# A change to a kernel

A Trainium2 kernel in raw Bass. Each change is traced through the code before it is run; then its result is given, and at the end why.

## The inputs

From the reference program:

~~~python
kernel_name = 'mk_xattn_ffn_d1_seqx_r8_6a6c9f'
~~~

The reference program's inputs, by name, type and shape:

~~~text
x: float32 [16, 256, 128]
ctx_1024: float32 [16, 1601, 128]
mask_BxS2_ik0: int32 [16, 1601]
L0_xattn_Wq: float32 [128, 128]
L0_xattn_bq: float32 [128]
L0_xattn_Wk: float32 [128, 128]
L0_xattn_bk: float32 [128]
L0_xattn_Wv: float32 [128, 128]
L0_xattn_bv: float32 [128]
L0_ffn_norm_scale: float32 [128]
L0_ffn_w_router: float32 [8, 128]
L0_ffn_w_up: float32 [8, 512, 128]
L0_ffn_w_down: float32 [8, 128, 256]
~~~

## The kernel

This version passes the check below. Parts that the changes do not touch are left out, as marked.

~~~python
from contextlib import ExitStack
import concourse.bass as bass
from concourse import mybir
F32 = mybir.dt.float32
F32R = mybir.dt.float32r
I32 = mybir.dt.int32
U32 = mybir.dt.uint32
ALU = mybir.AluOpType
ACT = mybir.ActivationFunctionType
AX = mybir.AxisListType
P = 128
LN_EPS = 1e-5
# ... lines 13 to 16 left out
BANK = 512
def wait(eng, sem, value):
    if not isinstance(value, int) or value > 0:
        eng.wait_ge(sem, value)
def xattn_moe(nc, x, ctx_rows, ctx_cols, mask, wq_t, wk_t, wv, bq, bk, bv, norm_scale, w_router_t,
              w_up_t, w_down_t, out):
    B, SQ, D = x.shape
    SK = ctx_rows.shape[1]
    E, _, H2 = w_up_t.shape
    H = H2 // 2
    QT = SQ // P
    UNITS = B * QT
    SCORE_CHUNKS = 4
# ... lines 30 to 37 left out
    SCALE = float(D) ** -0.5
    assert D == P and QT == 2 and B % 2 == 0 and B >= 6 and GROUPS == 4 and CW <= BANK and TAIL < P and HC == 2 and E == 8
    PAIRS = B // 2
    RING = 4
    TOP_K = 2
    FIRST_UNITS = UNITS * 3 // 4
    PHASES = 2
    NB = TOP_K * UNITS + E - 1
    FULL = TOP_K * FIRST_UNITS - E + 1
    COVERED = FULL + 2 * (E - 1) + 1
    SEGMENTS = 3 * E
    REGION = (UNITS + 1) * P
    ROWS = E * REGION + (E - 1) * P
    W = D + 2
    KEPT = 8
    FILLS = 2 * E - 1
    XR = 12
# ... lines 55 to 68 stand in the diff
    out_tiles = out.rearrange("b (p t) d -> p b t d", t=QT)
    rows_in = nc.dram_tensor("rows_in", [ROWS, W], F32, kind="Internal").ap()
    parts = nc.dram_tensor("parts", [TOP_K * TOK + FILLS * P, D], F32, kind="Internal").ap()
    part_tiles = parts[0:TOP_K * TOK].rearrange("(p u c) d -> p u c d", p=P, c=TOP_K)
    mbias_dram = nc.dram_tensor("mbias_dram", [B, SK], F32, kind="Internal").ap()
    st = ExitStack()
    with st:
        def sb(name, shape, dt=F32):
            return st.enter_context(nc.sbuf_tensor(name, shape, dt))
        def sem(name):
            return st.enter_context(nc.semaphore(name))
        wqt_sb = sb("wqt_sb", [P, D])
        wqk_sb = sb("wqk_sb", [P, D])
        side_sb = sb("side_sb", [P, 1])
        wqbk_rows = sb("wqbk_rows", [P, D + 1])
        xn1_wqbk = sb("xn1_wqbk", [P, QT, D + 1])
# ... lines 85 to 101 left out
        x_in = sb("x_in", [P, 2, QT, D])
        xn1 = sb("xn1", [P, 2, QT, D + 1])
# ... lines 104 to 111 left out
        qbk = sb("qbk", [P, 2, QT])
        st1 = sb("st1", [P, QT, 6])
        mv1 = sb("mv1", [P, QT, 2])
        ve1 = sb("ve1", [P, QT])
        rstd1 = sb("rstd1", [P, QT])
        attention = sb("attention", [P, max(SKE + 2 * SK + KT * P, ROOM * TOP_K * D)])
# ... lines 118 to 146 left out
        hot = sb("hot", [P, TOP_K, UNITS, E])
        both = sb("both", [P, UNITS, E], F32R)
        seen = sb("seen", [P, UNITS + 1, E], F32R)
        kept = sb("kept", [P, KEPT, TOP_K, W])
        base_all = sb("base_all", [P, UNITS, D])
        place = sb("place", [P, TOP_K, UNITS], I32)
        spot_k = sb("spot_k", [P, TOP_K, 2, E])
        place_f = sb("place_f", [P, TOP_K, 2])
        ones = sb("ones", [P, P])
        before = sb("before", [P, P])
# ... lines 157 to 160 left out
        limit_i = sb("limit_i", [P, E, UNITS], I32)
        limit = sb("limit", [P, E, UNITS])
        regions_i = sb("regions_i", [P, SEGMENTS + 1], I32)
        regions = sb("regions", [P, SEGMENTS + 1])
        count_i = sb("count_i", [P, NB], I32)
        count_f = sb("count_f", [P, NB])
        filled = sb("filled", [P, E, UNITS])
        reached = sb("reached", [P, 3, E])
        segments = sb("segments", [P, SEGMENTS])
        starts = sb("starts", [P, SEGMENTS + 1])
        begins = sb("begins", [P, SEGMENTS + 1])
        offsets = sb("offsets", [P, SEGMENTS + 1])
        jump = sb("jump", [P, SEGMENTS])
        past = sb("past", [P, max(FULL * E, (NB - FULL) * SEGMENTS)])
        turns = sb("turns", [P, FULL])
        owner_f = sb("owner_f", [P, FULL])
        start_f = sb("start_f", [P, FULL])
        ends_f = sb("ends_f", [P, PHASES, E])
        row_end = sb("row_end", [P, E], I32)
# ... lines 180 to 187 stand in the diff
        got = attention[:, 0:ROOM * TOP_K * D].rearrange("p (u c d) -> p u c d", u=ROOM, c=TOP_K)
        ps = st.enter_context(nc.psum_tensor("ps", [P, 8, BANK], F32))
        ps_scores = ps[:, 0:SCORE_CHUNKS, 0:CW]
        ps_turn = ps[:, 4:6, :]
        ps_o = ps[:, 6, :]
        ps_misc = ps[:, 7, :]
        RANK = 384
        s_consts_qk = sem("query_key_consts_loaded")
        s_consts = sem("other_consts_loaded")
        s_wdn = sem("down_weights_loaded")
        s_wup = sem("up_weights_loaded")
        s_wup_high = sem("up_weights_high")
        s_wup_low = sem("up_weights_low")
# ... lines 201 to 210 left out
        s_stored = sem("stored")
# ... lines 212 to 215 left out
        s_got = [sem(f"parts_loaded{n}") for n in range(UNITS // CH)]
# ... lines 217 to 237 left out
        s_up = sem("up_ready")
# ... lines 239 to 247 left out
        s_xt_high = sem("block_turned_high")
# ... lines 249 to 276 left out
        s_lg = sem("logits_read")
        s_top = sem("top_ready")
        s_sd = sem("sdiff_ready")
        s_topf = sem("top_f_ready")
        s_den = sem("den_ready")
        s_w1 = sem("gate1_ready")
        s_gates = sem("gates_ready")
        s_sg = sem("sg_ready")
        s_h = sem("h_ready")
        s_y2 = sem("block_result_ready")
        s_plan = sem("dispatch_step")
        s_place = sem("places_ready")
        s_hot = sem("choices_marked")
        s_spot = sem("spots_marked")
        s_summed = sem("spots_summed")
        s_owner = sem("owners_ready")
        s_part = sem("choices_summed")
        s_final = sem("result_ready")
        block = st.enter_context(nc.Block())
        def is_unit(u):
            return not isinstance(u, int) or 0 <= u < UNITS
        def is_block(m):
            return not isinstance(m, int) or 0 <= m < NB
        def run(eng, slot, before_steps, step):
            for u in range(UNITS - 1):
                slot(u // 4, u % 4)
            before_steps()
            for m in range(NB + 3):
                step(m)
# ... lines 306 to 311 stand in the diff
        @block.sync
        def _(sp):
            def load_x(b):
                wait(sp, s_xn1, b - 1)
                wait(sp, s_xb, b - 1)
                sp.dma_start(x_in[:, b % 2], x_tiles[b]).then_inc(s_x[b % 2], 16)
            def load_columns(b):
                wait(sp, s_ctxt_low, b)
                sp.dma_start(ctxt_in[:], ctx_cols[b]).then_inc(s_ctxt, 16)
            def load_mask_bias(b):
                if b == 1:
                    sp.wait_ge(s_mstore, 16)
                wait(sp, s_max, QT * (b - 1))
                sp.dma_start(mbias[:, b % 2, 0:SK], mbias_dram[b].partition_broadcast(P)).then_inc(s_mbias[b % 2], 16)
            def load_rows(b):
                wait(sp, s_pv, QT * (b - 1))
# ... lines 328 to 330 left out
            def load_expert(e):
                wait(sp, s_wup_low, e)
                sp.dma_start(wup_in[:].unsqueeze(1), w_up_t[bass.ds(e, 1)].rearrange("e d h -> d e h")).then_inc(s_wup, 16)
# ... lines 334 to 345 left out
                sp.dma_start(dst, src).then_inc(s_consts, 16)
            for b in range(1, B):
                load_columns(b)
                load_mask_bias(b)
                if b + 1 < B:
                    load_x(b + 1)
                load_rows(b)
                if b % 2 == 1:
                    load_expert(b // 2)
            end_regs = [sp.alloc_register(f"row_end{e}") for e in range(E)]
            start_regs = [sp.alloc_register(f"start_row{k}") for k in range(CH)]
            def fill_rest():
                sp.wait_ge(s_filler, 2)
                sp.dma_start(rows_in[E * REGION:ROWS].rearrange("(n p) w -> p n w", p=P), filler[:, E:FILLS]).then_inc(s_fill, 16)
            def fill_end(e):
                if e == 0:
                    sp.wait_ge(s_owner, 2)
                    sp.load(end_regs, row_end[0:1])
                row = sp.snap(end_regs[e], min_val=0, max_val=E * REGION - P)
                sp.dma_start(rows_in[bass.ds(row, P)], filler[:, e]).then_inc(s_fill, 16)
            def scattered(units):
                for r in range(KEPT):
                    sp.wait_ge(s_scat[r], 16 * TOP_K * len(range(r, units, KEPT)))
            def load_block(m):
                k = m % CH
                if m == 0:
                    sp.wait_ge(s_owner, 1)
                    scattered(FIRST_UNITS)
                if m == FULL:
                    sp.wait_ge(s_fill, 16 * (E + 1))
                    scattered(UNITS)
                if k == 0 or m == FULL:
                    n = min(CH - k, (FULL if m < FULL else NB) - m)
                    sp.load(start_regs[k:k + n], start_row[0:1, m:m + n])
                sent(sp, m - XR)
                row = sp.snap(start_regs[k], min_val=0, max_val=ROWS - P)
                sp.dma_start(blk_x[:, m % XR], rows_in[bass.ds(row, P)]).then_inc(s_blk[m % XR], 16)
            def load_parts(u, n):
                done = COVERED if u < FIRST_UNITS else NB
                if u in (0, FIRST_UNITS):
                    for m in range(done - XR, done):
                        sent(sp, m)
                if u == 0:
                    sp.wait_ge(s_exp, UNITS)
# ... lines 390 to 414 stand in the diff
        def _(pool):
            def make_xb(i, j):
                b = 2 * i + j
                pool.wait_ge(s_x[j], 16 * (i + 1))
                wait(pool, s_base, QT * (b - 1))
                wait(pool, s_xn2, QT * (b - 1))
                for t in range(QT):
                    last = pool.tensor_tensor(x1[:, 2 * j + t], x_in[:, j, t], bv_rows[:], ALU.add)
                last.then_inc(s_xb, 1)
            def rstd_of_x(i, j):
                pool.wait_ge(s_ve1, 2 * i + j + 1)
                wait(pool, s_xn1, 2 * i + j)
                pool.tensor_tensor(rstd1[:], ve1[:], minus_half[:], ALU.pow).then_inc(s_rs1, 1)
            def coefficients(i, k):
                u = 4 * i + k
                if is_unit(u - 1):
# ... lines 431 to 437 left out
                    pool.tensor_tensor(shift2[:, j], rstd2[:, j], minus_mean[:].broadcast_to([P, 2]), ALU.mult)
                    pool.tensor_tensor(scale2[:, j], rstd2[:, j, 0:1], ones[:, 0:1], ALU.add).then_inc(s_coef, 1)
            def count_batch(b):
                at = 2 * b
                us = slice(2 * b, 2 * b + 2)
                pool.wait_ge(s_hot, 2 * b + 2)
                pool.tensor_tensor(both[:, us], hot[:, 0, us], hot[:, 1, us], ALU.add).then_inc(s_both, 1)
                pool.wait_ge(s_both, b + 1)
                for n in range(2):
                    wait(pool, s_seen, 2 * b + n)
                    pool.tensor_tensor(seen[:, at + n + 1], seen[:, at + n].bitcast(F32), both[:, 2 * b + n].bitcast(F32),
                                       ALU.add).then_inc(s_seen, 1)
            def name_results(b):
                r = 2 * b % KEPT
                pool.wait_ge(s_xn2, 2 * b + 2)
                pool.iota(kept[:, r:r + 2, :, D].bitcast(I32), pattern=[[TOP_K, 2], [1, TOP_K]], base=2 * b * TOP_K,
                          channel_multiplier=TOP_K * UNITS).then_inc(s_ids, 1)
# ... lines 455 to 480 left out
            pool.memset(ones[:], 1.0).then_inc(s_tables, 1)
            pool.iota(count_i[:], pattern=[[1, NB]], base=0, channel_multiplier=0).then_inc(s_tables, 1)
            pool.iota(region_i[:], pattern=[[REGION // P, E]], base=0, channel_multiplier=0).then_inc(s_tables, 1)
            pool.iota(limit_i[:], pattern=[[REGION, E], [P, UNITS]], base=0, channel_multiplier=0).then_inc(s_tables, 1)
            pool.iota(regions_i[:, 0:SEGMENTS], pattern=[[0, 3], [REGION, E]], base=0,
                      channel_multiplier=0).then_inc(s_tables, 1)
            pool.iota(regions_i[:, SEGMENTS:SEGMENTS + 1], pattern=[[0, 1]], base=E * REGION,
                      channel_multiplier=0).then_inc(s_tables, 1)
            pool.memset(starts[:], 0.0).then_inc(s_tables, 1)
            pool.memset(begins[:], 0.0).then_inc(s_tables, 1)
# ... lines 491 to 494 left out
            pool.affine_select(out=before[:], in_=ones[:], compare_op=ALU.is_gt, fill=0.0, base=0,
                               pattern=[[1, P]], channel_multiplier=-1).then_inc(s_tables, 1)
            pool.tensor_copy(count_f[:], count_i[:]).then_inc(s_tables, 1)
            pool.tensor_copy(ones_r[:], ones[:]).then_inc(s_tables, 1)
            pool.tensor_copy(seen[:, 0], region_i[:]).then_inc(s_tables, 1)
            pool.tensor_copy(limit[:], limit_i[:]).then_inc(s_tables, 1)
            pool.tensor_copy(regions[:], regions_i[:]).then_inc(s_tables, 1)
# ... lines 502 to 506 left out
            def slot(u):
# ... lines 508 to 529 left out
            for u in range(UNITS - 1):
                slot(u)
            for u, m in enumerate(LATE_SLOTS):
                if m < 3:
                    slot(UNITS - 1 + u)
            for m in range(NB):
                if m + 3 in LATE_SLOTS:
                    slot(UNITS - 1 + LATE_SLOTS.index(m + 3))
                if m + 2 == LATE_SLOTS[3]:
                    for n in range(TOP_K + 1):
                        scatter(TOP_K * (UNITS - 4) + 1 + n)
                if m == LAST_RANK:
                    for n in range(2 * TOP_K):
                        scatter(TOP_K * (UNITS - 2) + n)
                send_result(m)
        @block.scalar
        def _(act):
            act.wait_ge(s_pool, 3)
            act.activation(warm[:], minus_half[:, 0:1], ACT.Exp)
            def prep_xt(i, j):
# ... lines 550 to 552 left out
                act.activation(xt_sb[:], ps_misc[:, 0:SQ], ACT.Copy).then_inc(s_xtc, 1)
            def norm_unit(u):
# ... lines 555 to 557 left out
                act.activation(kept[:, u % KEPT, :, 0:D], x1[:, u % RING:u % RING + 1].broadcast_to([P, TOP_K, D]),
                               ACT.Identity, bias=shift2[:, u % 2, 1:2], scale=rstd2[:, u % 2, 1:2]).then_inc(s_xn2, 1)
            def add_skip(u):
                act.activation(base_all[:, u], x1[:, u % RING], ACT.Identity, bias=shift2[:, u % 2, 0:1],
# ... lines 562 to 571 left out
            def copy_turned_row(u):
                act.wait_ge(s_rt, u + 1)
                wait(act, s_logits, u - 1)
                act.activation(xnt[:, u % 2], ps_misc[:, 0:P], ACT.Copy).then_inc(s_rtc, 1)
            def copy_probs_t(u, g):
# ... lines 577 to 579 left out
                act.activation(probs_t[:, g * BANK:(g + 1) * BANK], ps_turn[:, g % 2], ACT.Copy).then_inc(s_pt_act, 1)
            def copy_o(u):
                act.wait_ge(s_pv, u + 1)
                wait(act, s_attn, u - 1)
                act.activation(o_t[:, u % 2], ps_o[:, 0:P], ACT.Copy).then_inc(s_ot, 1)
# ... lines 585 to 630 left out
            def slot(i, k):
                (even_slot, odd_slot)[k % 2](i, k)
            def split_ctxt(i, j):
                b = 2 * i + j
                act.wait_ge(s_ctxt, 16 * (b + 1))
                wait(act, s_scores, QT * (b - 1))
                act.activation(ctxt_high[:, j, 0:SK], ctxt_in[:], ACT.Copy).then_inc(s_ctxt_high, 1)
            def split_up_weights(e):
                act.wait_ge(s_wup, 16 * (e + 1))
                if e == 0:
                    act.wait_ge(s_consts, N_CONSTS)
                act.activation(wup_high[:, bass.ds(e, 1)], wup_in[:].unsqueeze(1), ACT.Copy,
                               scale=norm_col[:]).then_inc(s_wup_high, 1)
            prep_xt(0, 0)
            split_ctxt(0, 0)
            act.wait_ge(s_mrows, 1)
            act.dma_start(mbias_dram, mbias_rows).then_inc(s_mstore, 16)
            exp_unit(0, 0)
# ... lines 649 to 663 stand in the diff
                    act.activation(hid_t[:, m % 2], ps[:, 4 + m % 2, 0:HC * P], ACT.Copy).then_inc(s_htc, 1)
                if is_block(m - 3):
                    n = m - 3
                    act.wait_ge(s_down, n + 1)
# ... lines 668 to 674 stand in the diff
                dve.memset(spare[:, n:n + 1], 0.0)
            def ln1_stats(i, j):
                dve.wait_ge(s_x[j], 16 * (i + 1))
                for t in range(QT):
                    last = dve.bn_stats(st1[:, t], x_in[:, j, t])
                last.then_inc(s_st1, 1)
            def ln1_moments(i, j):
                dve.wait_ge(s_st1, 2 * i + j + 1)
                take_waits(0)
                for t in range(QT):
                    last = dve.bn_aggr(mv1[:, t], st1[:, t])
                last.then_inc(s_mv1, 1)
            def ln1_var(i, j):
                dve.wait_ge(s_mv1, 2 * i + j + 1)
                dve.tensor_scalar(ve1[:], mv1[:, :, 1], LN_EPS, None, ALU.add).then_inc(s_ve1, 1)
            def ln1_norm(i, j):
# ... lines 691 to 693 left out
                for t in range(QT):
                    last = dve.tensor_scalar(xn1[:, j, t, 0:D], x_in[:, j, t], mv1[:, t, 0:1], rstd1[:, t:t + 1],
                                             ALU.subtract, ALU.mult)
                last.then_inc(s_xn1, 1)
            def gt_first(i, j):
                b = 2 * i + j
                dve.wait_ge(s_gt, b + 1)
                wait(dve, s_scores, QT * (b - 1))
                dve.tensor_scalar(gt_high[:, j], ps_misc[:, 0:SQ], side_sb[:, 0:1], None, ALU.add).then_inc(s_gth, 1)
            def gt_second(i, j):
                b = 2 * i + j
                dve.wait_ge(s_gth, b + 1)
                dve.scalar_tensor_tensor(gt_low[:, j], ps_misc[:, 0:SQ], side_sb[:, 0:1], gt_high[:, j].bitcast(F32),
                                         ALU.add, ALU.subtract).then_inc(s_gtc, 1)
            def query_bias(i, j):
                b = 2 * i + j
                dve.wait_ge(s_xn1, b + 1)
                wait(dve, s_ebias, QT * (b - 1))
                take_waits(5)
                for t in range(QT):
                    last = dve.tensor_tensor_reduce(out=xn1_wqbk[:, t], in0=xn1[:, j, t], in1=wqbk_rows[:], scale=1.0, scalar=0.0,
                                                    op0=ALU.mult, op1=ALU.add, accum_out=qbk[:, j, t:t + 1])
                last.then_inc(s_qbk, 1)
            def maximum(i, k):
# ... lines 718 to 723 left out
                dve.tensor_tensor_reduce(out=scores.rearrange("p (c w) -> p c w", c=SCORE_CHUNKS), in0=ps_scores,
                                         in1=mbias[:, j].rearrange("p (c w) -> p c w", c=SCORE_CHUNKS), scale=1.0,
                                         scalar=LOWEST, op0=ALU.add, op1=ALU.max,
                                         accum_out=smax[:, k:k + 1]).then_inc(s_max, 1)
            def bias_sum(i, k):
# ... lines 729 to 732 left out
                dve.tensor_scalar(smax2[:, k:k + 1], smax[:, k:k + 1], qbk[:, j, k % 2:k % 2 + 1], -SCALE, ALU.add,
                                  ALU.mult).then_inc(s_max2, 1)
            def bias(i, k):
                u = 4 * i + k
                dve.wait_ge(s_max2, u + 1)
                dve.scalar_tensor_tensor(ebias[:, k:k + 1], qbk[:, k // 2, k % 2:k % 2 + 1], SCALE, smax2[:, k:k + 1],
                                         ALU.mult, ALU.add).then_inc(s_ebias, 1)
# ... lines 740 to 744 left out
            def post(i, kk):
# ... lines 746 to 750 left out
                dve.scalar_tensor_tensor(x1[:, r], ps_o[:, 0:D], rsum[:, r:r + 1], x1[:, r], ALU.mult,
                                         ALU.add).then_inc(s_x1, 1)
# ... lines 753 to 761 left out
            def ln2_var(i, kk):
# ... lines 763 to 767 left out
                dve.scalar_tensor_tensor(ve2[:], ve_mul[:], mv2[:, 1:2], ve_add[:], ALU.mult, ALU.add).then_inc(s_ve2, 1)
                wait(dve, s_coef, u)
                dve.tensor_scalar(minus_mean[:], mv2[:, 0:1], -1.0, None, ALU.mult).then_inc(s_mm, 1)
# ... lines 771 to 778 left out
            def best_difference(i, kk):
                wait(dve, s_e2, 4 * i + kk)
                dve.tensor_tensor(sdiff[:], top[:, 1:2], top[:, 0:1], ALU.subtract).then_inc(s_sd, 1)
# ... lines 782 to 786 left out
            def gates_sum(i, kk):
                dve.wait_ge(s_e2, 4 * i + kk + 1)
                dve.tensor_scalar(den[:], e2[:, kk % 2], 1.0, None, ALU.add).then_inc(s_den, 1)
            def gates_hot(i, kk):
                u = 4 * i + kk
                dve.wait_ge(s_topf, u + 1)
                dve.tensor_tensor(hot[:, :, u], iota_f[:].unsqueeze(1).broadcast_to([P, TOP_K, E]),
                                  top_f[:, kk % 2].unsqueeze(2).broadcast_to([P, TOP_K, E]), ALU.is_equal).then_inc(s_hot, 1)
# ... lines 795 to 798 left out
            def gates_second(i, kk):
                dve.wait_ge(s_w1, 4 * i + kk + 1)
                w = unit_gates(i, kk)
                dve.tensor_tensor(w[:, 1:2], w[:, 0:1], e2[:, kk % 2], ALU.mult).then_inc(s_gates, 1)
            def split_ctxt(i, j):
                b = 2 * i + j
                dve.wait_ge(s_ctxt_high, b + 1)
                wait(dve, s_scores, QT * (b - 1))
                dve.tensor_tensor(ctxt_low[:, j, 0:SK], ctxt_in[:], ctxt_high[:, j, 0:SK].bitcast(F32),
                                  ALU.subtract).then_inc(s_ctxt_low, 1)
            def split_up_weights(e):
                dve.wait_ge(s_wup_high, e + 1)
                dve.scalar_tensor_tensor(wup_low[:, bass.ds(e, 1)], wup_in[:].unsqueeze(1), norm_col[:],
                                         wup_high[:, bass.ds(e, 1)].bitcast(F32), ALU.mult, ALU.subtract).then_inc(s_wup_low, 1)
# ... lines 813 to 818 left out
            def even_slot(i, k):
# ... lines 820 to 861 left out
                if u == UNITS - 2:
                    split_up_weights(i)
                if u == FIRST_UNITS + 4:
                    table_full()
            def odd_slot(i, k):
# ... lines 867 to 896 left out
                    ln1_var(i + 1, k // 2)
                if is_unit(u - 2):
                    best_index(i, k - 2)
                if is_unit(u):
                    last_probs_t(i, k)
                if is_unit(u - 2):
                    best_difference(i, k - 2)
                    best_number(i, k - 2)
                if k == 3 and is_unit(u + 1):
                    split_up_weights(i)
                if is_unit(u + 3):
                    ln1_norm(i + 1, k // 2)
# ... lines 909 to 915 stand in the diff
                ln1_stats(i, j)
                ln1_moments(i, j)
                ln1_var(i, j)
                ln1_norm(i, j)
            ln1(0, 0)
            dve.wait_ge(s_wqk, 1)
            dve.tensor_copy(wqk_sb[:], ps_turn[:, 0, 0:D])
            dve.tensor_copy(wqbk_rows[:], ps_turn[:, 0, D:2 * D + 1])
            dve.tensor_copy(side_sb[:], ps_turn[:, 0, 2 * D + 1:2 * D + 2]).then_inc(s_wqkc, 1)
            dve.wait_ge(s_pad, 3)
            gt_first(0, 0)
            gt_second(0, 0)
            split_ctxt(0, 0)
            dve.wait_ge(s_mbias[0], 16)
            dve.tensor_scalar(mbias[:, 0, 0:SK], mbias[:, 0, 0:SK].bitcast(I32), 0, MASKED, ALU.is_equal,
                              ALU.mult).then_inc(s_mfirst, 1)
            dve.wait_ge(s_mask, 16)
            dve.tensor_scalar(mbias_rows, mask_i, 0, MASKED, ALU.is_equal, ALU.mult).then_inc(s_mrows, 1)
# ... lines 934 to 942 left out
            dve.tensor_scalar(wr_sb[:], wr_in[:], norm_col[:], None, ALU.mult).then_inc(s_wr, 1)
            planned = [0]
            def then(instruction):
                planned[0] += 1
                instruction.then_inc(s_plan, 1)
                dve.wait_ge(s_plan, planned[0])
            def find_places(b):
                us = slice(2 * b, 2 * b + 2)
                dve.wait_ge(s_rank, b + 1)
                if 2 * b + 2 in (FIRST_UNITS, UNITS):
                    g = 0 if 2 * b + 2 == FIRST_UNITS else 1
                    then(dve.tensor_copy(ends_f[:, g], ps_misc[:, RANK + 2 * E:RANK + 3 * E]))
                spots = ps_misc[:, RANK:RANK + 2 * E].rearrange("p (u e) -> p u e", u=2)
                dve.tensor_tensor(spot_k[:], hot[:, :, us], spots.unsqueeze(1).broadcast_to([P, TOP_K, 2, E]),
                                  ALU.mult).then_inc(s_spot, 1)
                dve.wait_ge(s_spot, b + 1)
                dve.tensor_reduce(place_f[:], spot_k[:], AX.X, ALU.add).then_inc(s_summed, 1)
                dve.wait_ge(s_summed, b + 1)
                dve.tensor_copy(place[:, :, us], place_f[:]).then_inc(s_place, 1)
            def reach(n, ends, units, first, compare):
                shape = [P, E, units]
                then(dve.tensor_tensor(filled[:, :, 0:units], ends.unsqueeze(2).broadcast_to(shape),
                                       limit[:, :, first:first + units], compare))
                return dve.tensor_reduce(reached[:, n], filled[:, :, 0:units], AX.X, ALU.add)
            def order_segments(n):
                then(dve.tensor_tensor_scan(begins[:, 1:n + 1], ones[:, 0:n], segments[:, 0:n], 0.0, ALU.mult, ALU.add))
                then(dve.tensor_tensor(offsets[:, 0:n + 1], starts[:, 0:n + 1], begins[:, 0:n + 1], ALU.subtract))
                then(dve.scalar_tensor_tensor(offsets[:, 0:n + 1], offsets[:, 0:n + 1], float(P), regions[:, 0:n + 1], ALU.mult,
                                              ALU.add))
                then(dve.tensor_tensor(jump[:, 0:n], offsets[:, 1:n + 1], offsets[:, 0:n], ALU.subtract))
            def table_full():
                dve.wait_ge(s_tables, 15)
                then(reach(0, ends_f[:, 0], FIRST_UNITS, 1, ALU.is_ge))
                then(reach(1, ends_f[:, 0], FIRST_UNITS, 0, ALU.is_gt))
                dve.tensor_copy(starts[:, E:SEGMENTS].rearrange("p (a e) -> p a e", e=E), reached[:, 0:2])
# ... lines 978 to 1013 stand in the diff
                    dve.wait_ge(s_base, UNITS)
                us = slice(CH * n % ROOM, CH * n % ROOM + CH)
                dve.wait_ge(s_got[n], 16)
                dve.tensor_tensor(got[:, us, 0], got[:, us, 0], got[:, us, 1], ALU.add).then_inc(s_part, 1)
            def add_base(n):
                us = slice(CH * n % ROOM, CH * n % ROOM + CH)
                dve.wait_ge(s_part, n + 1)
# ... lines 1021 to 1028 stand in the diff
                                             ALU.mult).then_inc(s_sg, 1)
                    dve.wait_ge(s_sg, m + 1)
# ... lines 1031 to 1048 stand in the diff
        def _(pe):
            pe.wait_ge(s_consts_qk, N_CONSTS)
            pe.wait_ge(s_pad, 3)
            pe.wait_ge(s_ident, 1)
            def prep_xt(i, j):
                b = 2 * i + j
                pe.wait_ge(s_xn1, b + 1)
                wait(pe, s_lg, 2 * b - 4)
                wait(pe, s_spot, b - 3)
                wait(pe, s_gtc, b)
                for t in range(QT):
                    last = pe.transpose(ps_misc[:, t * P:(t + 1) * P], xn1[:, j, t, 0:D], ident[:])
                last.then_inc(s_xt, 1)
# ... lines 1062 to 1065 left out
            def score(i, k, chunks):
# ... lines 1067 to 1072 left out
                for c in chunks:
                    products = ((gt_high, ctxt_high), (gt_high, ctxt_low), (gt_low, ctxt_high))
                    for m, (queries, keys) in enumerate(products):
                        last = pe.matmul(ps_scores[:, c], queries[:, j, (k % 2) * P:(k % 2 + 1) * P],
                                         keys[:, j, c * CW:(c + 1) * CW], start=m == 0, stop=m == len(products) - 1)
                if SCORE_CHUNKS - 1 in chunks:
                    last.then_inc(s_scores, 1)
            def turn(i, k, g):
# ... lines 1081 to 1087 left out
                for t in range(4 * g, min(4 * g + 4, KT)):
                    n = batch_part(t)
                    last = pe.transpose(ps_turn[0:n, g % 2, (t - 4 * g) * P:(t - 4 * g + 1) * P],
                                        probs[:, k % 2, t * P:t * P + n], ident[:])
                last.then_inc(s_turned, 1)
            def times_ctx(i, k, g):
# ... lines 1094 to 1102 left out
                for t in range(4 * g, min(4 * g + 4, KT)):
                    n = batch_part(t)
                    last = pe.matmul(ps_o[:, 0:P], ctx_sb[0:n, j, t], probs_t[0:n, t * P:(t + 1) * P],
                                     start=t == 0, stop=t == KT - 1)
                if g == GROUPS - 1:
                    last.then_inc(s_pv, 1)
# ... lines 1109 to 1126 left out
            def even_slot(i, k):
                u = 4 * i + k
                nxt = (i, 1) if k == 0 else (i + 1, 0)
                first, second = range(SCORE_CHUNKS // 2), range(SCORE_CHUNKS // 2, SCORE_CHUNKS)
                if is_unit(u + 1):
                    score(i, k + 1, first)
# ... lines 1133 to 1157 left out
            def odd_slot(i, k):
                u = 4 * i + k
                following = (i, k + 1) if k < 3 else (i + 1, 0)
                first, second = range(SCORE_CHUNKS // 2), range(SCORE_CHUNKS // 2, SCORE_CHUNKS)
                if is_unit(u + 1):
                    score(*following, first)
# ... lines 1164 to 1185 left out
            def slot(i, k):
# ... lines 1187 to 1189 left out
            pe.matmul(weights[:, D:2 * D], bk_col[:].broadcast_to([P, P]), wqt_sb[:], start=True, stop=True)
            pe.matmul(weights[:, 2 * D:2 * D + 1], bq_col[:].broadcast_to([P, P]), bk_col[:], start=True, stop=True)
# ... lines 1192 to 1196 left out
            def rank_batch(b):
# ... lines 1198 to 1201 left out
                pe.wait_ge(s_lg, min(2 * b + 4, UNITS))
                spots = ps_misc[:, RANK:RANK + 2 * E]
                pe.matmul(spots, before_r[:], both[:, 2 * b:2 * b + 2].rearrange("p u e -> p (u e)"), start=True, stop=False)
                last = pe.matmul(spots, ones_r[:], seen[:, at:at + 2].rearrange("p u e -> p (u e)"), start=False, stop=True)
                if 2 * b + 2 in (FIRST_UNITS, UNITS):
                    last = pe.matmul(ps_misc[:, RANK + 2 * E:RANK + 3 * E], ones_r[:], seen[:, at + 2], start=True, stop=True)
                last.then_inc(s_rank, 1)
            def turn_block(m):
                pe.wait_ge(s_blk[m % XR], 16 * (m // XR + 1))
                wait(pe, s_xt_low, m)
                pe.transpose(ps[:, 0, 0:P], blk_x[:, m % XR, 0:D], ident[:]).then_inc(s_bxt, 1)
            owner_regs = [pe.alloc_register(f"owner{k}") for k in range(2 * CH)]
            def load_owners(m):
                n = min(CH, NB - m)
                k = m % (2 * CH)
                pe.load(owner_regs[k:k + n], owner[0:1, m:m + n])
            def expert(m):
                return pe.snap(owner_regs[m % (2 * CH)], min_val=0, max_val=E - 1)
# ... lines 1220 to 1239 stand in the diff
                        pe.wait_ge(s_pt_dve, UNITS)
                        pe.wait_ge(s_pt_act, 3 * UNITS)
                    wait(pe, s_htc, m - 3)
                    for c in range(HC):
                        last = pe.transpose(ps[:, 4 + m % 2, c * P:(c + 1) * P], hid[:, m % 2, c * P:(c + 1) * P], ident[:])
                    last.then_inc(s_ht, 1)
                if is_block(m - 3):
                    e = expert(m - 3)
                    pe.wait_ge(s_htc, m - 2)
                    if m == 3:
                        pe.wait_ge(s_x1, UNITS)
                    wait(pe, s_y2, m - 4)
                    for c in range(HC):
                        last = pe.matmul(ps[:, (1, 6)[m % 2], 0:D], hid_t[:, (m - 3) % 2, c * P:(c + 1) * P],
                                         wdn_sb[:, bass.ds(e, 1), c].rearrange("p a d -> p (a d)"),
                                         start=c == 0, stop=c == HC - 1)
                    last.then_inc(s_down, 1)
                if m == LAST_RANK:
                    rank_batch(B - 1)
            def before_steps():
                pe.wait_ge(s_wdn, 16 * E)
                pe.wait_ge(s_wup_low, E)
# ... lines 1262 to 1268 stand in the diff
    import numpy as np
    import concourse.bacc as bacc
    from concourse.bass_utils import run_bass_kernel_spmd
    def turned(a, *axes):
        return np.ascontiguousarray(np.asarray(a).transpose(*axes))
    arrays = {
        "x": np.ascontiguousarray(x),
        "ctx_rows": np.ascontiguousarray(ctx_1024),
        "ctx_cols": turned(ctx_1024, 0, 2, 1),
        "mask": np.ascontiguousarray(mask_BxS2_ik0),
        "wq_t": turned(L0_xattn_Wq, 1, 0),
        "wk_t": turned(L0_xattn_Wk, 1, 0),
        "wv": np.ascontiguousarray(L0_xattn_Wv),
# ... lines 1282 to 1295 left out
~~~

## The check

Each version is built for the chip and then run in the instruction-level simulator with its race detector on. The run must end, and the outputs must be finite and agree with the reference within bounds. A version can fail by a data race, a semaphore race, a deadlock, NaN or inf, wrong values, a read of memory that it has not written, or a refusal by the build. The simulator fills memory that was never written with NaN and refuses most reads of bytes that still belong to an earlier tile.

## Change 1, to the kernel above

~~~diff
--- before.py
+++ after.py
@@ -55,14 +55,14 @@
     YR = 6
     ROOM = 24
     CH = 4
-    LATE_SLOTS = [0, 2, 5, 8]
-    LAST_RANK = 11
+    LATE_SLOTS = [0, 2, 6, 9]
+    LAST_RANK = 12
+    TABLE_STEP = LAST_RANK + 3
+    AHEAD = 2
     FILL_LOAD = FULL - E - 4
-    PART_LOAD = COVERED + 8
     SUM_STEP = COVERED + 10
     SUMMED_EARLY = 2
-    STORED_EARLY = SUMMED_EARLY // 2
-    assert E == PAIRS and FIRST_UNITS % 4 == 0 and FIRST_UNITS <= ROOM and PART_LOAD + FIRST_UNITS // CH <= NB
+    assert E == PAIRS and FIRST_UNITS % 4 == 0 and FIRST_UNITS <= ROOM
     def batch_part(t):
         return P if t < KT - 1 else TAIL
     x_tiles = x.rearrange("b (p t) d -> b p t d", t=QT)
@@ -180,8 +180,8 @@
         owner = sb("owner", [P, NB], I32)
         start_row = sb("start_row", [P, NB], I32)
         blk_x = sb("blk_x", [P, XR, W])
-        xt_high = sb("xt_high", [P, 2, P], F32R)
-        xt_low = sb("xt_low", [P, 2, P], F32R)
+        xt_high = sb("xt_high", [P, AHEAD + 1, P], F32R)
+        xt_low = sb("xt_low", [P, AHEAD + 1, P], F32R)
         inner = mbias[:].rearrange("p a n -> p (a n)")[:, YR * D:YR * D + 4 * 2 * H].rearrange("p (s j h) -> p s j h", s=4, j=2)
         th, sg, hid, hid_t = inner[:, 0], inner[:, 1], inner[:, 2], inner[:, 3]
         blk_y = mbias[:].rearrange("p a n -> p (a n)")[:, 0:YR * D].rearrange("p (j d) -> p j d", j=YR)
@@ -306,6 +306,11 @@
                 if m in LATE_SLOTS:
                     u = UNITS - 1 + LATE_SLOTS.index(m)
                     slot(u // 4, u % 4)
+        def store(eng, n):
+            eng.wait_ge(s_final, n + 1)
+            us = slice(CH * n, CH * n + CH)
+            eng.dma_start(out_tiles[:, CH * n // QT:CH * (n + 1) // QT],
+                          base_all[:, us].rearrange("p (b t) d -> p b t d", t=QT)).then_inc(s_stored, 16)
         def sent(eng, m):
             if m >= 0:
                 eng.wait_ge(s_sent[m % XR], 16 * (m // XR + 1))
@@ -390,25 +395,15 @@
                     sp.wait_ge(s_pv, UNITS)
                 wait(sp, s_final, -(-(u + n - ROOM) // CH))
                 sp.dma_start(got[:, u % ROOM:u % ROOM + n], part_tiles[:, u:u + n]).then_inc(s_got[u // CH], 16)
-            def store(n):
-                sp.wait_ge(s_final, n + 1)
-                us = slice(CH * n, CH * n + CH)
-                sp.dma_start(out_tiles[:, CH * n // QT:CH * (n + 1) // QT],
-                             base_all[:, us].rearrange("p (b t) d -> p b t d", t=QT)).then_inc(s_stored, 16)
             fill_rest()
             for m in range(NB):
                 load_block(m)
                 if FILL_LOAD <= m < FILL_LOAD + E:
                     fill_end(m - FILL_LOAD)
-                n = m - PART_LOAD
-                if 0 <= n < FIRST_UNITS // CH:
-                    load_parts(CH * n, CH)
-            for n in range(STORED_EARLY):
-                store(n)
-            for u in range(FIRST_UNITS, UNITS, CH):
+            for u in range(0, UNITS, CH):
                 load_parts(u, CH)
-            for n in range(STORED_EARLY, UNITS // CH):
-                store(n)
+            for n in range(FIRST_UNITS // CH, UNITS // CH):
+                store(sp, n)
             sp.wait_ge(s_stored, 16 * UNITS // CH)
         N_CONSTS = 4 * 16
         @block.gpsimd
@@ -649,15 +644,18 @@
             split_ctxt(0, 1)
             def block_xt(m):
                 act.wait_ge(s_bxt, m + 1)
-                wait(act, s_up, m - 1)
-                act.activation(xt_high[:, m % 2], ps[:, 0, 0:P], ACT.Copy).then_inc(s_xt_high, 1)
+                wait(act, s_up, m - AHEAD)
+                act.activation(xt_high[:, m % (AHEAD + 1)], ps[:, 0, 0:P], ACT.Copy).then_inc(s_xt_high, 1)
+            def before_steps():
+                for m in range(AHEAD):
+                    block_xt(m)
             def step(m):
-                if is_block(m + 1):
-                    block_xt(m + 1)
                 if is_block(m):
                     act.wait_ge(s_up, m + 1)
                     wait(act, s_sg, m - 1)
                     act.activation(th[:, m % 2], ps[:, 2 + m % 2, H:H2], ACT.Tanh, scale=0.5).then_inc(s_th, 1)
+                if is_block(m + AHEAD):
+                    block_xt(m + AHEAD)
                 if is_block(m - 2):
                     act.wait_ge(s_ht, m - 1)
                     wait(act, s_down, m - 3)
@@ -668,7 +666,9 @@
                     sent(act, n - YR)
                     act.activation(blk_y[:, n % YR], ps[:, (1, 6)[m % 2], 0:D], ACT.Copy,
                                    scale=blk_x[:, n % XR, D + 1:D + 2]).then_inc(s_y2, 1)
-            run(act, slot, lambda: block_xt(0), step)
+            run(act, slot, before_steps, step)
+            for n in range(FIRST_UNITS // CH):
+                store(act, n)
         @block.vector
         def _(dve):
             def take_waits(n):
@@ -909,7 +909,7 @@
                 if u >= 5:
                     find_places((u - 5) // 2)
                 if u == FIRST_UNITS + 5:
-                    table_rows(0, FULL, E)
+                    table_rows()
             def slot(i, k):
                 (even_slot, odd_slot)[k % 2](i, k)
             def ln1(i, j):
@@ -978,36 +978,54 @@
                 dve.tensor_tensor(segments[:, E:2 * E], reached[:, 1], reached[:, 0], ALU.subtract)
                 then(dve.tensor_copy(segments[:, 0:E], reached[:, 0]))
                 order_segments(E)
-            def table_all():
-                dve.tensor_copy(row_end[:], ends_f[:, 1])
-                then(reach(2, ends_f[:, 1], UNITS, 0, ALU.is_gt))
-                then(dve.tensor_tensor(segments[:, 2 * E:SEGMENTS], reached[:, 2], reached[:, 1], ALU.subtract))
-                order_segments(SEGMENTS)
-            def table_owners(first, end, n):
-                js = end - first
-                passed = past[:, 0:js * n].rearrange("p (j s) -> p j s", s=n)
-                then(dve.tensor_tensor(passed, begins[:, 1:n + 1].unsqueeze(1).broadcast_to([P, js, n]),
-                                       count_f[:, first:end].unsqueeze(2).broadcast_to([P, js, n]), ALU.is_le))
-                then(dve.tensor_reduce(owner_f[:, 0:js], passed, AX.X, ALU.add))
-                if n > E:
+            def table_rows():
+                passed = past[:, 0:FULL * E].rearrange("p (j s) -> p j s", s=E)
+                then(dve.tensor_tensor(passed, begins[:, 1:E + 1].unsqueeze(1).broadcast_to([P, FULL, E]),
+                                       count_f[:, 0:FULL].unsqueeze(2).broadcast_to([P, FULL, E]), ALU.is_le))
+                then(dve.tensor_reduce(owner_f[:], passed, AX.X, ALU.add))
+                dve.tensor_scalar(owner[:, 0:FULL], owner_f[:], E - 1.0, None, ALU.min)
+                then(dve.tensor_tensor(passed, passed, jump[:, 0:E].unsqueeze(1).broadcast_to([P, FULL, E]), ALU.mult))
+                then(dve.tensor_reduce(start_f[:], passed, AX.X, ALU.add))
+                dve.scalar_tensor_tensor(start_row[:, 0:FULL], count_f[:, 0:FULL], float(P), start_f[:], ALU.mult,
+                                         ALU.add).then_inc(s_owner, 1)
+            def table_rest(n):
+                js = NB - FULL
+                passed = past[:, 0:js * SEGMENTS].rearrange("p (j s) -> p j s", s=SEGMENTS)
+                if n == 0:
+                    dve.tensor_copy(row_end[:], ends_f[:, 1])
+                    then(dve.tensor_tensor(filled[:], ends_f[:, 1].unsqueeze(2).broadcast_to([P, E, UNITS]), limit[:], ALU.is_gt))
+                if n == 1:
+                    then(dve.tensor_reduce(reached[:, 2], filled[:], AX.X, ALU.add))
+                if n == 2:
+                    then(dve.tensor_tensor(segments[:, 2 * E:SEGMENTS], reached[:, 2], reached[:, 1], ALU.subtract))
+                    then(dve.tensor_tensor_scan(begins[:, 1:SEGMENTS + 1], ones[:, 0:SEGMENTS], segments[:], 0.0, ALU.mult, ALU.add))
+                if n == 3:
+                    then(dve.tensor_tensor(offsets[:], starts[:], begins[:], ALU.subtract))
+                    then(dve.scalar_tensor_tensor(offsets[:], offsets[:], float(P), regions[:], ALU.mult, ALU.add))
+                if n == 4:
+                    then(dve.tensor_tensor(jump[:], offsets[:, 1:SEGMENTS + 1], offsets[:, 0:SEGMENTS], ALU.subtract))
+                if n == 5:
+                    then(dve.tensor_tensor(passed, begins[:, 1:SEGMENTS + 1].unsqueeze(1).broadcast_to([P, js, SEGMENTS]),
+                                           count_f[:, FULL:NB].unsqueeze(2).broadcast_to([P, js, SEGMENTS]), ALU.is_le))
+                if n == 7:
+                    then(dve.tensor_reduce(owner_f[:, 0:js], passed, AX.X, ALU.add))
+                if n == 8:
                     then(dve.tensor_tensor(turns[:, 0:js], passed[:, :, E - 1], passed[:, :, 2 * E - 1], ALU.add))
                     then(dve.scalar_tensor_tensor(owner_f[:, 0:js], turns[:, 0:js], -float(E), owner_f[:, 0:js], ALU.mult,
                                                   ALU.add))
-                dve.tensor_scalar(owner[:, first:end], owner_f[:, 0:js], E - 1.0, None, ALU.min)
-            def table_starts(first, end, n):
-                js = end - first
-                passed = past[:, 0:js * n].rearrange("p (j s) -> p j s", s=n)
-                then(dve.tensor_tensor(passed, passed, jump[:, 0:n].unsqueeze(1).broadcast_to([P, js, n]), ALU.mult))
-                then(dve.tensor_reduce(start_f[:, 0:js], passed, AX.X, ALU.add))
-                dve.scalar_tensor_tensor(start_row[:, first:end], count_f[:, first:end], float(P), start_f[:, 0:js], ALU.mult,
-                                         ALU.add).then_inc(s_owner, 1)
-            def table_rows(first, end, n):
-                table_owners(first, end, n)
-                table_starts(first, end, n)
+                if n == 9:
+                    dve.tensor_scalar(owner[:, FULL:NB], owner_f[:, 0:js], E - 1.0, None, ALU.min)
+                if n == 10:
+                    then(dve.tensor_tensor(passed, passed, jump[:].unsqueeze(1).broadcast_to([P, js, SEGMENTS]), ALU.mult))
+                if n == 12:
+                    then(dve.tensor_reduce(start_f[:, 0:js], passed, AX.X, ALU.add))
+                if n == 13:
+                    dve.scalar_tensor_tensor(start_row[:, FULL:NB], count_f[:, FULL:NB], float(P), start_f[:, 0:js], ALU.mult,
+                                             ALU.add).then_inc(s_owner, 1)
             def split_block(m):
                 dve.wait_ge(s_xt_high, m + 1)
-                wait(dve, s_up, m - 1)
-                dve.tensor_tensor(xt_low[:, m % 2], ps[:, 0, 0:P], xt_high[:, m % 2].bitcast(F32),
+                wait(dve, s_up, m - AHEAD)
+                dve.tensor_tensor(xt_low[:, m % (AHEAD + 1)], ps[:, 0, 0:P], xt_high[:, m % (AHEAD + 1)].bitcast(F32),
                                   ALU.subtract).then_inc(s_xt_low, 1)
             def sum_choices(n):
                 if n == 0:
@@ -1021,8 +1039,6 @@
                 dve.tensor_tensor(base_all[:, CH * n:CH * n + CH], base_all[:, CH * n:CH * n + CH], got[:, us, 0],
                                   ALU.add).then_inc(s_final, 1)
             def step(m):
-                if is_block(m + 1):
-                    split_block(m + 1)
                 if is_block(m):
                     dve.wait_ge(s_th, m + 1)
                     dve.scalar_tensor_tensor(sg[:, m % 2], th[:, m % 2], 1.0, ps[:, 2 + m % 2, H:H2], ALU.add,
@@ -1031,18 +1047,18 @@
                     wait(dve, s_ht, m - 1)
                     dve.scalar_tensor_tensor(hid[:, m % 2], sg[:, m % 2], 0.5, ps[:, 2 + m % 2, 0:H], ALU.mult,
                                              ALU.mult).then_inc(s_h, 1)
+                if is_block(m + AHEAD):
+                    split_block(m + AHEAD)
                 if m == LAST_RANK + 1:
                     find_places(B - 1)
-                if m == LAST_RANK + 3:
-                    table_all()
-                if m == LAST_RANK + 5:
-                    table_owners(FULL, NB, SEGMENTS)
-                if m == LAST_RANK + 6:
-                    table_starts(FULL, NB, SEGMENTS)
+                table_rest(m - TABLE_STEP)
                 n = m - SUM_STEP
                 if 0 <= n < 2 * SUMMED_EARLY and n % 2 == 0:
                     (sum_choices, add_base)[n // 2 % 2](n // 4)
-            run(dve, slot, lambda: split_block(0), step)
+            def before_steps():
+                for m in range(AHEAD):
+                    split_block(m)
+            run(dve, slot, before_steps, step)
             for n in range(SUMMED_EARLY, 2 * (UNITS // CH)):
                 (sum_choices, add_base)[n % 2](n // 2)
         @block.tensor
@@ -1220,20 +1236,20 @@
             def step(m):
                 if m == FULL - CH - 1:
                     pe.wait_ge(s_owner, PHASES)
-                if is_block(m + 1):
-                    turn_block(m + 1)
                 if is_block(m):
                     e = expert(m)
                     pe.wait_ge(s_xt_low, m + 1)
                     wait(pe, s_h, m - 1)
                     products = ((xt_high, wup_high), (xt_high, wup_low), (xt_low, wup_high))
                     for n, (rows, weights) in enumerate(products):
-                        last = pe.matmul(ps[:, 2 + m % 2], rows[:, m % 2],
+                        last = pe.matmul(ps[:, 2 + m % 2], rows[:, m % (AHEAD + 1)],
                                          weights[:, bass.ds(e, 1)].rearrange("p a h -> p (a h)"), start=n == 0,
                                          stop=n == len(products) - 1)
                     last.then_inc(s_up, 1)
                     if m % CH == CH - 1 and is_block(m + 1):
                         load_owners(m + 1)
+                if is_block(m + AHEAD):
+                    turn_block(m + AHEAD)
                 if is_block(m - 2):
                     pe.wait_ge(s_h, m - 1)
                     if m == 2:
@@ -1262,7 +1278,8 @@
                 pe.wait_ge(s_max, UNITS)
                 pe.wait_ge(s_owner, 1)
                 load_owners(0)
-                turn_block(0)
+                for m in range(AHEAD):
+                    turn_block(m)
             run(pe, slot, before_steps, step)
 def kernel(x, ctx_1024, mask_BxS2_ik0, L0_xattn_Wq, L0_xattn_bq, L0_xattn_Wk, L0_xattn_bk, L0_xattn_Wv,
            L0_xattn_bv, L0_ffn_norm_scale, L0_ffn_w_router, L0_ffn_w_up, L0_ffn_w_down):
~~~

### Trace

1. The hunks, in order.
- Constants: LATE_SLOTS becomes [0, 2, 6, 9], LAST_RANK 12, TABLE_STEP = LAST_RANK + 3, AHEAD = 2. PART_LOAD and STORED_EARLY go. FILL_LOAD stays.
- `xt_high`, `xt_low` get AHEAD + 1 slots.
- `store(eng, n)` becomes shared: it waits on s_final, reads base_all, increments s_stored.
- SP: `load_parts` moves wholly after the block loop, and SP stores only the last groups.
- ACT: block_xt runs two blocks ahead, after the tanh, and ACT stores groups 0 to 5 at its end.
- DVE: the second table is cut into `table_rest(n)` pieces over steps, and split_block runs two ahead.
- PE: turn_block runs two ahead, after the up product, and indexes xt by m % 3.

2. Numbers. The asserts give E = 8 and E == PAIRS, so B = 16 and UNITS = 32. FIRST_UNITS = 24, NB = 64 + 7 = 71, FULL = 48 - 8 + 1 = 41, COVERED = 41 + 14 + 1 = 56, SEGMENTS = 24. FILL_LOAD = 41 - 8 - 4 = 29. TABLE_STEP = 15, SUM_STEP = 66.

3. Do three xt slots suffice? block_xt(m) does `wait(act, s_up, m - AHEAD)`. For m = 3 it writes slot 0, last used by block 0, and waits s_up >= 1, which is up(0) complete. For m = 30, slot 0 was used by block 27 and the wait is s_up >= 28, which is up(27). split_block carries the same wait for xt_low. PE reads `rows[:, m % (AHEAD + 1)]` after s_xt_low >= m + 1, which DVE raises only after s_xt_high. The slots are consistent.

4. Is PSUM bank 0 safe with a single transpose area? turn_block(m) does `wait(pe, s_xt_low, m)`, so block m - 1 has been read by DVE, and DVE reads only after ACT's copy through s_xt_high. At the start, turn_block(1) waits s_xt_low >= 1, given by split_block(0) in DVE's before_steps. The scores that shared bank 0 are covered by `pe.wait_ge(s_max, UNITS)`. No two engines meet there.

5. Can the prologue finish? PE: turn 0, turn 1. ACT: block_xt 0, 1 with non-positive s_up waits. DVE: split 0, 1. PE needs s_wup_low = E first; split_up_weights is in slot UNITS - 2, inside the range(UNITS - 1) slots. Step 0: PE up(0), then turn(2) waits s_xt_low >= 2, already reachable. ACT: tanh(0), then block_xt(2), whose s_up wait is 0. The chain starts.

6. Values in table_rest: n = 0 fills `filled` with 32 units, n = 1 reduces it, n = 2 writes segments and scans begins, n = 3 offsets, n = 4 jump, n = 5 passed over 30 x 24, n = 7 owner_f, n = 8 correction, n = 9 owner, n = 10 the product, n = 12 start_f, n = 13 start_row. These are the old operations in the old order, each dependent pair separated by `then`. ends_f[:, 1] comes from find_places(15) at step 13, also through `then`. `owner_f[:]` and `start_f[:]` have FULL columns, matching table_rows.

7. When does s_owner reach 2? Printed increments are table_rows, at slot FIRST_UNITS + 5, and table_rest at n == 13. `table_rest(m - TABLE_STEP)` gives n = 13 at step m = 28. In the earlier code it was step LAST_RANK + 6 = 17. So the second table is now later by eleven steps, and each waiter has to be compared with that.

8. PE waiter: `if m == FULL - CH - 1: pe.wait_ge(s_owner, PHASES)`, at m = 36. DVE's step 28 needs nothing of PE's step 36. No cycle by this waiter.

9. SP waiter: fill_end(0) has `sp.wait_ge(s_owner, 2)`, called when m == FILL_LOAD = 29, directly after load_block(29). SP issues in program order, so load_block(30) comes only after that wait passes. Does DVE's step 28 need block 30? The step's order is: sg and hid of block 28, then `if is_block(m + AHEAD): split_block(m + AHEAD)`, which is split_block(30), then find_places, then `table_rest(m - TABLE_STEP)`. So split_block(30) precedes the increment on DVE.

10. Follow split_block(30). It waits s_xt_high >= 31. That is raised by block_xt(30) on ACT in step 28, which waits s_bxt >= 31. That is raised by turn_block(30) on PE in step 28, which waits `s_blk[30 % 12]` = s_blk[6] >= 16 * 3 = 48. The increments on s_blk[6] are load_block(6), (18) and (30); only 32 exist before load_block(30). load_block(30) stands behind fill_end(0) on SP, which waits for s_owner 2, which stands behind split_block(30) on DVE. The circle is SP -> DVE -> ACT -> PE -> SP.

11. Could anything break the circle? fill_end for e = 0 runs the wait unconditionally; no other printed code raises s_owner or s_blk[6]. With the earlier one-ahead order and step 17 there was slack; here block 30 is exactly the first load after the wait. Had the increment stood at step 27 the need would be block 29, which is loaded before the wait. The count is one step too late, for any timing.

12. Is step 28 reached? Step 27 uses split_block(29), and load_block(29) is issued before fill_end(0). Its `sent(sp, 17)` needs block 17's result, produced around step 20. Late slots 0, 2, 6, 9 are finished well before, and the last rank on PE at step 12 precedes find_places(15) at DVE step 13. Pool's slots for 6 and 9 run at its m = 3 and 6, its last scatters at m = 12. Some lines of Pool's slot and scatter are left out, but nothing printed blocks there.

13. Remaining places. ACT's stores 0 to 5 wait s_final 1 to 6; DVE's final loop needs s_got from SP's load_parts, and load_parts(24) waits s_final >= 1. ACT's stores are not needed by these, and the last s_stored count is 16 * 8 = 128 from six ACT and two SP stores. That part would end properly, were it reached.

14. Weighing. The slot rings, bank 0 and the table arithmetic hold. The certain fault is the cycle at block 30: SP in fill_end(0), DVE in split_block(30), ACT in block_xt(30), PE in turn_block(30). It does not depend on schedule and comes before any output is stored. The forecast is a hang.

Verdict before the run: it deadlocks (chance of passing: 3 in 100).

### Result

The version deadlocked.

~~~text
DeadlockException: Deadlock detected!
simulate(): machine quiescent with 6 timeline(s) still parked — deadlock:
  Core 0: PE waits for SP, SP waits for DVE, DVE waits for PE.
  Core 0: PE is stuck at I-9683 (EventSemaphore, just before kernel.py:1228): block_rows_loaded6 (Sem126) is 32 and must be >= 48. SP I-499 (DMACopy, kernel.py:387) would add 16, but comes 4 instructions after I-484, where SP is stuck; 3 more instructions would add to it.
  Core 0: SP is stuck at I-484 (TensorLoad, kernel.py:368): owners_ready (Sem236) is 1 and must be >= 2. DVE I-6121 (TensorScalarPtr, kernel.py:1023) would add 1, but comes 3 instructions after I-6117, where DVE is stuck.
  Core 0: DVE is stuck at I-6117 (TensorScalarPtr, kernel.py:1048): hidden_turned (Sem183) is 26 and must be >= 27. PE I-9688 (Matmult, kernel.py:1260) would add 1, but comes 4 instructions after I-9683, where PE is stuck; 44 more instructions would add to it.
  Core 0: PL is stuck at I-1829 (RegisterMove, just before kernel.py:523): block_result_ready (Sem230) is 25 and must be >= 26. ACT I-3200 (Activation, kernel.py:667) would add 1, but comes 5 instructions after I-3193, where ACT is stuck; 45 more instructions would add to it.
  Core 0: ACT is stuck at I-3193 (EventSemaphore, just before kernel.py:648): block_turned (Sem181) is 30 and must be >= 31. PE I-9684 (Matmult, kernel.py:1228) would add 1, but comes 1 instruction after I-9683, where PE is stuck; 40 more instructions would add to it.
~~~

## Trying a fix

Steps 9 to 11 found this: SP's wait at 1 of 2 on owners_ready in fill_end(0) holds back block 30, so block_rows_loaded6 stays 32 of 48. The fills must start later but finish before block FULL; FILL_LOAD supplies both and keeps the spread table.

~~~diff
--- before.py
+++ after.py
@@ -60,5 +60,5 @@
     TABLE_STEP = LAST_RANK + 3
     AHEAD = 2
-    FILL_LOAD = FULL - E - 4
+    FILL_LOAD = FULL - E
     SUM_STEP = COVERED + 10
     SUMMED_EARLY = 2
~~~

The eight fills now follow loads 33 to 40. DVE's step 28 needs nothing beyond block 30, so s_owner can reach 2; load 33 itself needs only result 21. All nine fill increments are still issued before load_block(41) waits for 144. The fill rows lie outside the first-phase full blocks. The remaining risk is a race or wait in the tail, where stores moved to ACT and part loads moved behind the block loop, never reached before. Chance of passing: 88 in 100.

The patched version passed the check.

The run confirms that the later fills break the cycle, and that the new tail passes (the patched version was not run on a chip). This cures the fault and keeps the change. It gives up lead: the last fill is now issued just before `load_block(41)` waits for all fills. "The fills must start later" is too strong: TABLE_STEP = LAST_RANK + 2 would raise the count at step 27, which needs only block 29.

## Why change 1 failed

The rule is each queue's program order together with its counts: an increment in a pipelined loop needs every block whose instructions stand before it on its own engine, or before the instructions it waits for on other engines.

In step 28 DVE first meets PE at `hid`, by `wait(dve, s_ht, m - 1)`. PE turns those hidden rows, of block 26, in its own step 28, but the new order puts `turn_block(30)` before them. ACT and Pool are held up behind this circle.

Before the change the increment stood at step LAST_RANK + 6 = 17, which with one block ahead needed block 18, loaded long before SP's wait. The same waits would hang a chip (not run).

The trace in hindsight. Steps 7, 9 and 11 decided it: an increment at DVE step 28 that needs block 30, against SP's wait before that load. Step 14 is false in "DVE in split_block(30)": DVE stops earlier in step 28, at `hid`. The circle named in step 10, "SP -> DVE -> ACT -> PE -> SP", is therefore not the one reported, which runs SP, DVE, PE. Step 9 lists `hid` before `split_block(30)` but passes over its wait on s_ht. `split_block(30)` would also block, had `hid` passed. Step 10 is false in "The increments on s_blk[6] are load_block(6), (18) and (30)": blocks 42, 54 and 66 add too, though the count before block 30 is right. Step 12 rested partly on left-out Pool lines; the stop in step 28 settles that this step is reached. Step 13 expected a proper end for the tail, and the patched version reached it and passed.

To carry over. When a signal's producer moves to later steps of a pipelined loop or look-ahead grows, compute the step of the increment that completes the awaited count and the highest block that step needs on every engine, and check that each load for those blocks is issued before the loader's wait on that signal.
